# A change to a kernel

A Trainium2 kernel in raw Bass. Each change is traced through the code before it is run; then its result is given, and at the end why.

## The inputs

From the reference program:

~~~python
kernel_name = 'mk_decoder_preln_d1_seqx_r8_ef5d93'
~~~

The reference program's inputs, by name, type and shape:

~~~text
x: float32 [4, 512, 128]
ctx_1024: float32 [4, 77, 128]
L0_attn_Wq: float32 [128, 128]
L0_attn_bq: float32 [128]
L0_attn_Wk: float32 [128, 128]
L0_attn_bk: float32 [128]
L0_attn_Wv: float32 [128, 128]
L0_attn_bv: float32 [128]
L0_attn_Wo: float32 [128, 128]
L0_attn_bo: float32 [128]
L0_attn_rel_key: float32 [256, 8]
L0_xattn_Wq: float32 [128, 128]
L0_xattn_Wk: float32 [128, 128]
L0_xattn_Wv: float32 [128, 128]
L0_xattn_Wp: float32 [128, 128]
L0_xattn_bp: float32 [128]
L0_xattn_ln_g: float32 [8]
L0_xattn_ln_b: float32 [8]
L0_ffn_gate_w: float32 [8, 128]
L0_ffn_lb_bias: float32 [8]
L0_ffn_w1: float32 [8, 128, 128]
L0_ffn_w2: float32 [8, 128, 128]
L0_ffn_cfc: float32 [128, 128]
L0_ffn_cproj: float32 [128, 128]
~~~

## The kernel

This version passes the check below. Parts that the changes do not touch are left out, as marked.

~~~python
from contextlib import ExitStack
import numpy as np
import concourse.bass as bass
from concourse import mybir
F32 = mybir.dt.float32
ALU = mybir.AluOpType
ACT = mybir.ActivationFunctionType
AX_X = mybir.AxisListType.X
B, S, D = 4, 512, 128
H, HD = 16, 8
HQ = 4
M = 77
E = 8
P = 256
T = 128
TB = S // T
QT = 4
QG = 16
HH = H // 2
HALF_ROWS = HH * HD
STEPS = S // QG
BS = T // QG
# ... lines 23 to 27 left out
XW = H * M
# ... lines 29 to 34 left out
def columns(pack):
    at, out = 0, {}
    for name, width in pack:
        out[name] = (at, at + width)
        at += width
    return out, at
def build(nc, x, ctx_in, pack_a, pack_b, rel_base, out):
# ... lines 42 to 47 stand in the diff
        def sem(name):
            return stack.enter_context(nc.semaphore(name))
        pa_sb = sb("pack_a_sb", [128, wide_a])
        pb_sb = sb("pack_b_sb", [128, wide_b])
        ca = {n: pa_sb[:, a:z] for n, (a, z) in cols_a.items()}
        cb = {n: pb_sb[:, a:z] for n, (a, z) in cols_b.items()}
        ident = ca["ident"]
        X = sb("X", [128, B * TB, D])
        stage = sb("stage", [128, TB, D])
        xc = sb("xc", [128, TB, D])
        sq = sb("sq", [128, TB, D])
# ... lines 59 to 72 stand in the diff
        pt_diag = sb("pt_diag", [128, 2, H, T])
        pt_full = [pt_even, pt_odd]
        ctx_k = sb("ctx_k", [M, B * D])
        ctx_v = sb("ctx_v", [M, B * D])
        khT = sb("khT", [128, B * M])
# ... lines 78 to 85 left out
        oT = sb("oT", [128, T])
        rec = sb("rec", [128, T])
        prob_flat = prob[:].rearrange("p a b c -> p (a b c)")
        diag_flat = pt_diag[:].rearrange("p a h i -> p (a h i)")
        stage_flat = stage[:].rearrange("p t d -> p (t d)")
# ... lines 91 to 97 stand in the diff
        for name, rows, width in (("scaled", 128, 1024), ("x_shift0", 128, 512), ("x_shift1", 128, 512), ("ctx", M, 512),
                                  ("ctxT", 128, B * M)):
            names[name] = scratch[0:rows, at:at + width]
            at += width
# ... lines 102 to 110 stand in the diff
        r_sum, r_inv = rt[:, 240:244], rt[:, 244:248]
        r_gt, r_eq = rt[:, 256:512], rt[:, 512:768]
        psS = stack.enter_context(nc.psum_tensor("psS", [128, 4, 512], F32))
        psT = stack.enter_context(nc.psum_tensor("psT", [128, 2, 512], F32))
        psO = stack.enter_context(nc.psum_tensor("psO", [128, 512], F32))
        psM = stack.enter_context(nc.psum_tensor("psM", [128, 512], F32))
# ... lines 117 to 119 left out
        q_stored, out_stored = sem("q_stored"), sem("out_stored")
# ... lines 121 to 124 left out
        vec_step = sem("vec_step")
# ... lines 126 to 128 left out
        bias_added = sem("bias_added")
        transposed = sem("transposed")
        psT_read = [sem("psT_read0"), sem("psT_read1")]
        psT_ready = [sem("psT_ready0"), sem("psT_ready1")]
        q_ready, k_ready = sem("q_ready"), sem("k_ready")
        qT_ready = sem("qT_ready")
        v_ready = sem("v_ready")
        q_blk_ready, q_rel_ready = sem("q_blk_ready"), sem("q_rel_ready")
        scores_ready, max_ready = sem("scores_ready"), sem("max_ready")
        scores_read = sem("scores_read")
        psO_ready, psO_read = sem("psO_ready"), sem("psO_read")
        spread_ready, sums_ready = sem("spread_ready"), sem("sums_ready")
        y_ready, y_added = sem("y_ready"), sem("y_added")
# ... lines 142 to 148 left out
        x_heads_ready, x_heads_read = sem("x_heads_ready"), sem("x_heads_read")
        x_tokens_ready, x_tokens_read = sem("x_tokens_ready"), sem("x_tokens_read")
        x_queries_ready, x_queries_read = sem("x_queries_ready"), sem("x_queries_read")
        x_probe_ready, x_probe_read = sem("x_probe_ready"), sem("x_probe_read")
        x_shift_ready, x_shift_read = sem("x_shift_ready"), sem("x_shift_read")
        xs_ready, xs_exp = sem("xs_ready"), sem("xs_exp")
# ... lines 155 to 168 stand in the diff
        def blocks():
            return list(enumerate(ORDER))
        def width(blk, u):
# ... lines 172 to 176 left out
        def unit_base():
            at, first = 0, {}
# ... lines 179 to 188 left out
        def copies_of(g, u, i):
            blk = ORDER[g % TB]
            js = units(blk)[i]
            bank = psT[:, (first_unit[g, u] + i) % 2, :]
# ... lines 193 to 198 left out
            if js[-1] == blk:
                w, at = width(0, u), 256 * len(whole)
# ... lines 201 to 205 left out
        def probes(f):
            return TB + (f - 1) * 2 * TB if f else 0
# ... lines 208 to 212 left out
        def _(sp):
# ... lines 214 to 225 left out
            for half in range(2):
                for i in range(QT):
                    at = HALF_ROWS * half + HD * i
# ... lines 229 to 233 left out
            def load_queries(b, turns, slots_used):
                q_now = q_dram[bass.ds(b, 1)]
                for n, blk in turns:
                    if slots_used:
                        sp.wait_ge(q_rel_ready, b * TB + n - 1)
                    for half in range(2):
                        for i in range(QT):
                            at = HALF_ROWS * half + HD * i
                            sp.dma_start(q_rep[at:at + HD, n % 2, :, :],
                                         q_now[:, HALF_ROWS * half:HALF_ROWS * (half + 1), (blk + 1) * T:(blk + 2) * T]
                                         .rearrange("o (h d) i -> d (o h) i", d=HD)).then_inc(q_rep_loaded[n % 2], 16)
            store_queries(0)
            sp.wait_ge(q_stored, 16)
            sp.wait_ge(const_ready, 1)
            load_queries(0, blocks()[:2], False)
            with sp.Fori(1, B) as b:
                store_queries(b)
            sp.wait_ge(q_stored, 16 * B)
# ... lines 252 to 265 stand in the diff
            nc.gpsimd.memset(x_max[:], 0.0).then_inc(x_max_cleared, 1)
            def add_bias(b):
                pool.wait_ge(ln_var, b + 1)
                xt = X[:, b * TB:(b + 1) * TB, :]
                nc.gpsimd.tensor_tensor(xt, xt, cb["bo"].unsqueeze(1).to_broadcast([128, TB, D]),
                                        ALU.add).then_inc(bias_added, 1)
# ... lines 272 to 274 left out
            def root_tokens(b):
                pool.wait_ge(ln_var, b + 1)
                root(stat, TB)
# ... lines 278 to 284 left out
            def prepare(f):
                pool.wait_ge(ln_var, B + f + 1)
                xt = X[:, f * TB:(f + 1) * TB, :]
# ... lines 288 to 340 left out
            pool.wait_ge(qT_ready, 1 + ONE)
# ... lines 342 to 344 left out
            def copy_values():
                pool.wait_ge(ctx_v_copied, 1)
                pool.wait_ge(psO_ready, PRO + BLOCKS)
# ... lines 348 to 353 left out
            copy_values()
            mask_keys(2)
            mask_keys(3)
# ... lines 357 to 377 stand in the diff
                    act.wait_ge(psT_ready[half], b + 1 + ONE)
                    if half == 0:
                        act.wait_ge(psO_ready, b + ONE)
                    nc.scalar.activation(xnT[:, half * 256:half * 256 + 256], psT[:, half, 0:256],
                                         ACT.Copy).then_inc(psT_read[half], 1)
                act.wait_ge(k_ready, b + 1)
                nc.scalar.activation(kT[:, b * S:(b + 1) * S], psS[:, 1, :], ACT.Identity,
                                     bias=ca["bk"]).then_inc(scores_read, 1)
# ... lines 386 to 388 left out
            nc.scalar.activation(ctxT, psM[:, 0:B * M], ACT.Copy).then_inc(c_copied, 1)
            project(2)
            act.wait_ge(c_kv, 1)
            nc.scalar.activation(ctx_k[:], psS[0:M, 2, :], ACT.Copy).then_inc(ctx_k_copied, 1)
# ... lines 393 to 410 left out
            def copy_keys(half):
                act.wait_ge(piece_ready, half + 1)
                at = half * 2 * M
# ... lines 414 to 428 left out
            for s in range(ALL_STEPS):
                g, u = divmod(s, BS)
                b, n = divmod(g, TB)
                wide = width(ORDER[n], u)
# ... lines 433 to 456 left out
                    copy_heads_half(b - 2, 0)
                if b > 1 and n == 1 and u == 1:
                    copy_heads_half(b - 2, 1)
# ... lines 460 to 476 stand in the diff
                    act.wait_ge(xs_ready, TB * (f - 1))
                nc.scalar.activation(x_shift[f % 2], psT[:, 1, :], ACT.Copy).then_inc(x_shift_read, 1)
            def copy_heads(f):
                act.wait_ge(x_heads_ready, f - 1)
                nc.scalar.activation(x_qT[:, f, :], psT[:, 0, :], ACT.Identity, scale=cb["ln_g"],
                                     bias=cb["ln_b"]).then_inc(x_heads_read, 1)
            def x_exp(n):
                act.wait_ge(xs_ready, n + 1)
                if n > 1:
                    act.wait_ge(x_weighted, n - 1)
                nc.scalar.activation(x_pT[n % 2], psS[0:M], ACT.Exp).then_inc(xs_exp, 1)
            def copy_out(b):
                act.wait_ge(x_weighted, HQ * (b + 1))
                if b:
                    act.wait_ge(x_y_ready, b)
                nc.scalar.activation(x_sum, psM[:], ACT.Copy).then_inc(x_sums_read, 1)
                nc.scalar.activation(x_oT, psO[:], ACT.Copy).then_inc(x_o_read, 1)
            copy_shift(0)
            for b in range(B):
# ... lines 496 to 500 left out
                x_exp(b * HQ + 1)
                if b == 0:
                    act.wait_ge(x_tokens_ready, 1)
# ... lines 504 to 533 stand in the diff
                def __init__(self):
                    self.base, self.n = 0, 0
                def loop(self, i, start, per):
                    self.base, self.n, self.per = start + i * per, 0, per
                def done(self):
                    assert self.n == self.per, self.n
                def link(self, ins):
                    self.n += 1
                    ins.then_inc(vec_step, 1)
                    dve.wait_ge(vec_step, self.base + self.n)
            c = Chain()
            LN, HN = 8, 8
            v = nc.vector
            def refine(st, groups, i):
                var, guess, t = st[:, 2, 0:groups], st[:, 5, 0:groups], st[:, 1, 0:groups]
                dve.wait_ge(seeded, i + 1)
                c.link(v.scalar_tensor_tensor(out=t, in0=var, scalar=-0.5, in1=guess, op0=ALU.mult, op1=ALU.mult))
                c.link(v.tensor_tensor(t, t, guess, ALU.mult))
                c.link(v.scalar_tensor_tensor(out=st[:, 3, 0:groups], in0=t, scalar=1.5, in1=guess,
                                              op0=ALU.add, op1=ALU.mult))
            def ln_mean(b):
                xt = X[:, bass.ds(b * TB, TB), :]
                c.link(v.reduce_sum(stat[:, 0, 0:TB], xt, AX_X))
                c.link(v.tensor_scalar(stat[:, 4, 0:TB], stat[:, 0, 0:TB], 1.0 / D, None, ALU.mult))
            def ln_subtract(b):
                xt = X[:, bass.ds(b * TB, TB), :]
                c.link(v.tensor_tensor(xc[:], xt, stat[:, 4, 0:TB].unsqueeze(2).to_broadcast([128, TB, D]),
                                       ALU.subtract))
            def ln_centre(b):
                ln_mean(b)
                ln_subtract(b)
            def ln_square():
                c.link(v.tensor_tensor(sq[:], xc[:], xc[:], ALU.mult))
            def ln_variance():
                ln_square()
                ln_sum()
            def ln_sum():
                c.link(v.reduce_sum(stat[:, 1, 0:TB], sq[:], AX_X))
                v.tensor_scalar(stat[:, 2, 0:TB], stat[:, 1, 0:TB], 1.0 / D, EPS,
                                ALU.mult, ALU.add).then_inc(ln_var, 1)
            def ln_scale(seeds, stage_used=None):
                refine(stat, TB, seeds)
                if stage_used is not None:
                    dve.wait_ge(psT_ready[1], stage_used)
                ln_multiply()
            def ln_multiply():
                v.tensor_tensor(stage[:], xc[:], stat[:, 3, 0:TB].unsqueeze(2).to_broadcast([128, TB, D]),
                                ALU.mult).then_inc(ln_done, 1)
# ... lines 582 to 598 left out
            def head_sum(sq_, st, groups):
                c.link(v.reduce_sum(st[:, 1, 0:groups], heads(sq_), AX_X))
                v.tensor_scalar(st[:, 2, 0:groups], st[:, 1, 0:groups], 1.0 / HD, EPS,
                                ALU.mult, ALU.add).then_inc(hn_var, 1)
            def head_scale(dst, xc_, st, parts, groups, seeds):
                refine(st, groups, seeds)
                head_multiply(dst, xc_, st, parts, groups)
            def head_multiply(dst, xc_, st, parts, groups):
                v.tensor_tensor(heads(dst), heads(xc_),
                                st[:, 3, 0:groups].unsqueeze(2).to_broadcast([parts, groups, HD]),
# ... lines 609 to 615 stand in the diff
                            ALU.subtract).then_inc(rel0_ready, 1)
            def project_q(b):
                dve.wait_ge(q_ready, b + 1)
                v.tensor_scalar(qT[:, b * S:(b + 1) * S], psS[:, 0, :], ca["bq"], SCALE,
                                ALU.add, ALU.mult).then_inc(qT_ready, 1)
            def project_v(b):
                dve.wait_ge(psO_ready, b + 1 + ONE)
                v.tensor_tensor(V[:, b * TB:(b + 1) * TB, :, :].rearrange("p t h d -> p t (h d)"),
                                psO[:].rearrange("p (t f) -> p t f", t=TB),
                                ca["bv"].unsqueeze(1).to_broadcast([128, TB, D]), ALU.add).then_inc(psO_read, 1)
# ... lines 626 to 643 left out
            def add_y(k, tile):
                dve.wait_ge(y_ready, k + 1)
                xt = X[:, bass.ds(tile, 1), :].rearrange("p o d -> p (o d)")
# ... lines 647 to 670 left out
            for s in range(ALL_STEPS):
                g, u = divmod(s, BS)
                wide = width(ORDER[g % TB], u)
# ... lines 674 to 714 left out
                if f >= 0 and n == 3 and u == 5:
                    head_sum(sq_flat, stat, TB * H)
                if f >= 1 and n == 0 and u == 4:
# ... lines 718 to 723 stand in the diff
                                psS[:, :, 0:XG * M].rearrange("p g (h j) -> p g h j", h=XG),
                                AX_X, ALU.max, negate=True).then_inc(x_probe_read, 1)
            def x_max_half(f, j):
                t, pair = divmod(j, 2)
                dve.wait_ge(x_probe_ready, probes(f) + j + 1)
                if j == 0:
                    dve.wait_ge(x_shift_ready, f)
                v.tensor_reduce(x_max[:, t * T:t * T + T].rearrange("p (g c) -> p g c", c=XG * HD)
# ... lines 732 to 745 stand in the diff
                dve.wait_ge(bias_added, B + b + 1)
                xt = X[:, b * TB:(b + 1) * TB, :]
                v.tensor_tensor(xt, y.rearrange("p (t d) -> p t d", t=TB), xt, ALU.add).then_inc(x_added, 1)
# ... lines 749 to 754 left out
            finish(BLOCKS - 1)
            x_max_all(1)
# ... lines 757 to 763 stand in the diff
            head_multiply(stage_flat, xc_flat, stat, 128, TB * H)
            x_max_half(1, 0)
            dve.wait_ge(y_added, BLOCKS + ONE)
            for b in range(B):
                more = b + 1 < B
                if more:
                    x_max_half(b + 1, 1)
                if b == 0:
                    ln_centre(B - 1)
# ... lines 773 to 784 stand in the diff
                    x_inverse(b - 1, 1)
                if more:
                    x_max_half(b + 1, 4)
                if b:
                    x_scale(b - 1)
                if b == 0:
# ... lines 791 to 805 stand in the diff
                    head_subtract(stage_flat, xc_flat, stat, 128, TB * H)
                if more:
                    x_max_half(b + 1, 7)
# ... lines 809 to 886 stand in the diff
                for half in range(2):
                    pe.wait_ge(psT_read[half], b + ONE)
                    for i in range(2):
                        ins = nc.tensor.transpose(psT[:, half, i * T:i * T + T], stage[:, 2 * half + i, :], ident)
                    ins.then_inc(psT_ready[half], 1)
                for half in range(2):
                    pe.wait_ge(psT_read[half], b + 1 + ONE)
                pe.wait_ge(qT_ready, b + ONE)
                mm(psS[:, 0, :], ca["wq"], xnT[:], start=True, stop=True).then_inc(q_ready, 1)
                pe.wait_ge(scores_read, b + ONE)
                mm(psS[:, 1, :], ca["wk"], xnT[:], start=True, stop=True).then_inc(k_ready, 1)
                pe.wait_ge(psO_read, b + ONE)
                for t in range(TB):
                    ins = mm(psO[:, t * D:t * D + D], xnT[:, t * T:t * T + T], ca["wv"], start=True, stop=True)
                ins.then_inc(psO_ready, 1)
# ... lines 902 to 917 left out
            def attend(i, parts):
                mine = [parts(quadrant * HQ + i) for quadrant in range(4)]
# ... lines 920 to 935 left out
            def scores(s):
# ... lines 937 to 939 left out
                wide = width(blk, u)
# ... lines 941 to 1019 left out
            def queries_piece(f, half):
                pe.wait_ge(piece_read, piece_at(f, 2 + half))
                for i in range(2):
                    at = (2 * half + i) * T
                    ins = mm(psM[:, 256 + i * D:256 + i * D + D], xnT[:, at:at + T], cb["xwq"], start=True, stop=True)
                ins.then_inc(piece_ready, 1)
            def heads_piece(f, half):
                pe.wait_ge(hn_done, f + 2)
                pe.wait_ge(piece_read, piece_at(f, 4 + half))
                for i in range(2):
                    at = (2 * half + i) * T
# ... lines 1031 to 1087 left out
            def front_experts(b, to):
                pe.wait_ge(ln_done, 2 * B + b + 1)
                for t in range(TB):
                    ins = nc.tensor.transpose(to[:, t * T:t * T + T], stage[:, t, :], ident)
                ins.then_inc(transposed, 1)
# ... lines 1093 to 1100 stand in the diff
                    pe.wait_ge(x_key_ready, f + 1)
                pe.wait_ge(x_probe_read, probes(f) + j)
                for i in range(2):
# ... lines 1104 to 1108 left out
            def x_shift_of(f):
                pe.wait_ge(x_probe_read, probes(f + 1))
# ... lines 1111 to 1147 left out
            def x_project(b, y):
                pe.wait_ge(x_o_scaled, b + 1)
                for t in range(TB):
                    ins = mm(y[:, t * D:t * D + D], x_oT[:, t * T:t * T + T], cb["xwp"], start=True, stop=True)
                ins.then_inc(x_y_ready, 1)
# ... lines 1153 to 1161 left out
            for b in range(B):
                more = b + 1 < B
# ... lines 1164 to 1181 left out
                if b == 0:
                    pe.wait_ge(x_probe_read, probes(b + 1) + 5)
                    pe.wait_ge(ln_done, 2 * B)
                    for t in range(TB):
                        ins = nc.tensor.transpose(psT[:, 0, t * T:t * T + T], stage[:, t, :], ident)
                    ins.then_inc(x_tokens_ready, 1)
# ... lines 1188 to 1199 stand in the diff
                    x_probe_half(b + 1, 6)
                    pe.wait_ge(x_probe_read, probes(b + 1) + 7)
                if b == 0:
# ... lines 1203 to 1213 stand in the diff
                        pe.wait_ge(x_queries_read, 1)
                    if b:
                        pe.wait_ge(x_added, b)
                    x_probe_half(b + 1, 7)
                x_weigh(b * HQ + 2)
                if more:
                    x_shift_of(b + 1)
# ... lines 1221 to 1259 stand in the diff
    for name, w in spec:
        a = parts[name]
        out[0:a.shape[0], at:at + w] = a
        at += w
    return out
def kernel(**inputs):
# ... lines 1266 to 1270 left out
    part = np.arange(128)
# ... lines 1272 to 1276 left out
    for half in range(2):
        query_mask[HALF_ROWS * half + QT * HD:HALF_ROWS * half + QT * HD + QT] = np.eye(QT)
    before = np.broadcast_to((np.arange(E)[None, :] < np.arange(E)[:, None]).astype(np.float32).reshape(1, -1),
# ... lines 1280 to 1287 left out
    for half in range(2):
# ... lines 1289 to 1313 left out
~~~

## The check

Each version is built for the chip and then run in the instruction-level simulator with its race detector on. The run must end, and the outputs must be finite and agree with the reference within bounds. A version can fail by a data race, a semaphore race, a deadlock, NaN or inf, wrong values, a read of memory that it has not written, or a refusal by the build. The simulator fills memory that was never written with NaN and refuses most reads of bytes that still belong to an earlier tile.

## Change 1, to the kernel above

~~~diff
--- before.py
+++ after.py
@@ -42,6 +42,7 @@
     cols_a, wide_a = columns(PACK_A)
     cols_b, wide_b = columns(PACK_B)
     q_dram = nc.dram_tensor("q_scratch", (B, D, T + S), F32, kind="Internal").ap()
+    w_dram = nc.dram_tensor("w_scratch", (B, E * S), F32, kind="Internal").ap()
     with ExitStack() as stack:
         def sb(name, shape):
             return stack.enter_context(nc.sbuf_tensor(name, shape, F32))
@@ -59,14 +60,15 @@
         xnT = sb("xnT", [128, S])
         stat = sb("stat", [128, 6, TB * H])
         qT = sb("qT", [128, B * S])
-        kT = sb("kT", [128, B * S])
-        V = sb("V", [128, B * TB, H, HD])
+        k_v = sb("k_v", [128, 2, B * S])
+        kT = k_v[:, 0, :]
+        V = k_v[:, 1, :].rearrange("p (t h d) -> p t h d", h=H, d=HD)
         V_now = sb("V_now", [128, TB, H, HQ * HD])
         rel0 = sb("rel0", [HD, P])
         rel = sb("rel_shifted", [128, RW])
         q_rep = sb("q_rep", [128, 2, HH, T])
-        q_blk = sb("q_blk", [128, 2, T, HH])
-        q_rel = sb("q_rel", [128, 2, T, HH])
+        q_both = sb("q_both", [128, 2, 2, T, HH])
+        q_blk, q_rel = q_both[:, 0], q_both[:, 1]
         prob = sb("prob", [128, 4, 2, S])
         pt_even = sb("pt_even", [128, 3, H, T])
         pt_odd = sb("pt_odd", [128, 1, H, T])
@@ -91,7 +93,7 @@
         x_pT = [prob_flat[0:M, i * XG * S:(i + 1) * XG * S].rearrange("p (g i) -> p g i", g=XG) for i in range(2)]
         x_key = [a.rearrange("p (h j) -> p h j", h=H) for a in
                  (x_key0[:], q_rep[:].rearrange("p a b c -> p (a b c)")[:, 0:XW],
-                  q_blk[:].rearrange("p a b c -> p (a b c)")[:, 0:XW], q_rel[:].rearrange("p a b c -> p (a b c)")[:, 0:XW])]
+                  q_blk.rearrange("p a b c -> p (a b c)")[:, 0:XW], q_rel.rearrange("p a b c -> p (a b c)")[:, 0:XW])]
         x_sum, x_oT = diag_flat[:, 0:S], diag_flat[:, S:2 * S]
         scratch = pt_even[:].rearrange("p a b c -> p (a b c)")
         names, at = {}, 0
@@ -102,9 +104,12 @@
         ctxT = names["ctxT"]
         x_shift = [names["x_shift0"], names["x_shift1"]]
         ctx_sb = names["ctx"].rearrange("p (b d) -> p b d", b=B)
-        xnT_next = qT[:, 0:S]
-        relu = prob_flat[:, 0:1024].rearrange("p (a b) -> p a b", a=2)
-        hidden = prob_flat[:, 1024:2048].rearrange("p (a b) -> p a b", a=2)
+        xn_of = [qT[:, b * S:(b + 1) * S] for b in range(B)]
+        relu = prob_flat[:, 0:3 * S].rearrange("p (a b) -> p a b", a=3)
+        hidden = prob_flat[:, 3 * S:6 * S].rearrange("p (a b) -> p a b", a=3)
+        w_all = [a.rearrange("p (e i) -> p e i", e=E) for a in
+                 (k_v[:].rearrange("p a b -> p (a b)"), q_both[:].rearrange("p a b c d -> p (a b c d)"))]
+        wT = xnT[0:TB * E, 0:T]
         rt = scratch[:, 5120:6144]
         r_exp, r_z, r_rank, r_sel = (rt[:, 32 * i:32 * i + 32] for i in range(4))
         r_sig, r_w, r_we = (rt[:, 32 * i:32 * i + 32] for i in range(4, 7))
@@ -155,14 +160,24 @@
         x_weighted, x_sums_read, x_o_read = sem("x_weighted"), sem("x_sums_read"), sem("x_o_read")
         x_rec_ready, x_o_scaled = sem("x_rec_ready"), sem("x_o_scaled")
         x_y_ready, x_added = sem("x_y_ready"), sem("x_added")
-        xn_copied, xn_moved = sem("xn_copied"), sem("xn_moved")
-        g_ready, g_exp, we_ready = sem("g_ready"), sem("g_exp"), sem("we_ready")
-        h_ready, h_relu, h_sq, e_ready, e_added = sem("h_ready"), sem("h_relu"), sem("h_sq"), sem("e_ready"), sem("e_added")
+        xn_copied = sem("xn_copied")
+        g_ready, g_exp, g_read, we_ready = sem("g_ready"), sem("g_exp"), sem("g_read"), sem("we_ready")
+        wT_ready, wT_copied, w_stored = sem("wT_ready"), sem("wT_copied"), sem("w_stored")
+        w_loaded = [sem("w_loaded%d" % c) for c in range(E // 2)]
+        h_ready, h_relu, h_sq, h_weighed = sem("h_ready"), sem("h_relu"), sem("h_sq"), sem("h_weighed")
+        e_ready, e_added = sem("e_ready"), sem("e_added")
         ONE = 1
         KEYS_AT = 11
         KEYS_SCALED = 19
         PRO = 1 + B
         UNITS = 48
+        TURNS = E + 1
+        ALL_TURNS = B * TURNS
+        def expert_of(i):
+            return (i - 1) % TURNS
+        def weighed_until(k):
+            b, i = divmod(k, TURNS)
+            return b * E + i
         BLOCKS = B * TB
         ALL_STEPS = B * STEPS
         ORDER = [TB - 2, 1, TB - 1, 0]
@@ -252,14 +267,33 @@
             load_queries(0, blocks()[2:], True)
             with sp.Fori(1, B) as b:
                 load_queries(b, blocks(), True)
-            with sp.Fori(0, B) as b:
-                sp.wait_ge(e_added, (b + 1) * (E + 1) + ONE)
-                sp.dma_start(out[bass.ds(b, 1)].rearrange("o (t p) d -> p (o t) d", p=T),
-                             X[:, bass.ds(b * TB, TB), :]).then_inc(out_stored, 16)
+            def spread_weights(b):
+                sp.wait_ge(wT_copied, b + 1)
+                sp.dma_start(w_dram[b].rearrange("(r i) -> r i", i=T), wT).then_inc(w_stored, 16)
+                sp.wait_ge(w_stored, 16 * (b + 1))
+                if b == 0:
+                    sp.wait_ge(scores_ready, ALL_STEPS)
+                    sp.wait_ge(v_ready, B)
+                if b == 1:
+                    sp.wait_ge(xs_ready, B * HQ)
+                if b > 1:
+                    sp.wait_ge(h_weighed, (b - 1) * E)
+                for c in range(E // 2):
+                    sp.dma_start(w_all[b % 2][:, 2 * c:2 * c + 2, :].rearrange("p e i -> p (e i)"),
+                                 w_dram[b:b + 1, 2 * c * S:(2 * c + 2) * S].to_broadcast([128, 2 * S])
+                                 ).then_inc(w_loaded[c], 16)
+            def store_tokens(b):
+                sp.wait_ge(e_added, b + 1)
+                sp.dma_start(out[b].rearrange("(t p) d -> p t d", p=T), X[:, b * TB:(b + 1) * TB, :]).then_inc(out_stored, 16)
+            spread_weights(0)
+            spread_weights(1)
+            for b in range(B):
+                store_tokens(b)
+                if b + 2 < B:
+                    spread_weights(b + 2)
             sp.wait_ge(out_stored, 16 * B)
         @block.gpsimd
         def _(pool):
-            pool.sem_inc(h_sq, ONE)
             nc.gpsimd.memset(q_rep[:], 1.0).then_inc(const_ready, 1)
             nc.gpsimd.memset(V_now[:], 0.0).then_inc(const_ready, 1)
             nc.gpsimd.memset(pt_diag[:], 0.0).then_inc(const_ready, 1)
@@ -357,21 +391,11 @@
             root_tokens(2 * B - 1)
             prepare(B - 1)
             root_heads(B - 1)
-            root_tokens(2 * B)
-            def experts(b, more):
-                for e in range(E + 1):
-                    pool.wait_ge(h_relu, b * (E + 1) + e + 1 + ONE)
-                    pool.wait_ge(e_ready, b * (E + 1) + max(e - 1, 0) + ONE)
-                    nc.gpsimd.tensor_tensor(hidden[:, e % 2], relu[:, e % 2], relu[:, e % 2],
-                                            ALU.mult).then_inc(h_sq, 1)
-                    if e == 3 and more:
-                        root_tokens(b + 2 * B + 1)
-            with pool.Fori(0, B - 1) as b:
-                experts(b, True)
-            experts(B - 1, False)
+            for b in range(B):
+                root_tokens(2 * B + b)
         @block.scalar
         def _(act):
-            for started in (*psT_read, scores_read, h_relu):
+            for started in (*psT_read, scores_read):
                 act.sem_inc(started, ONE)
             def project(b):
                 for half in range(2):
@@ -460,17 +484,19 @@
             copy_units(ALL_STEPS - 2)
             copy_units(ALL_STEPS - 1)
             copy_inverses(BLOCKS - 1)
-            def copy_tokens(b):
+            def copy_front(b, bank):
                 act.wait_ge(transposed, b + 1)
-                nc.scalar.activation(xnT_next, psO[:], ACT.Copy).then_inc(xn_copied, 1)
-            def copy_tokens_first():
-                act.wait_ge(transposed, 1)
-                nc.scalar.activation(xnT_next, psT[:, 0, :], ACT.Copy).then_inc(xn_copied, 1)
-            def move_tokens(b, logits):
-                act.wait_ge(xn_copied, b + 1)
-                nc.scalar.activation(xnT[:], xnT_next, ACT.Copy).then_inc(xn_moved, 1)
+                nc.scalar.activation(xn_of[b], bank, ACT.Copy).then_inc(xn_copied, 1)
+            def exp_gate(b, logits):
                 act.wait_ge(g_ready, b + 1)
+                if b:
+                    act.wait_ge(we_ready, 2 * b)
                 nc.scalar.activation(r_exp, logits, ACT.Exp, scale=-1.0).then_inc(g_exp, 1)
+            def copy_weights(b, bank):
+                act.wait_ge(wT_ready, b + 1)
+                if b:
+                    act.wait_ge(w_stored, 16 * b)
+                nc.scalar.activation(wT, bank, ACT.Copy).then_inc(wT_copied, 1)
             def copy_shift(f):
                 act.wait_ge(x_shift_ready, f + 1)
                 if f > 1:
@@ -504,30 +530,56 @@
                     nc.scalar.activation(xnT[:], psT[:, 0, :], ACT.Copy).then_inc(x_tokens_read, 1)
                 if b == 1:
                     copy_heads(3)
+                if b == 2:
+                    copy_front(0, psT[:, 0, :])
+                if b == 3:
+                    copy_weights(0, psT[0:TB * E, 1, 0:T])
                 x_exp(b * HQ + 2)
                 if b == 0:
                     act.wait_ge(x_queries_ready, 1)
                     nc.scalar.activation(stage_flat, psT[:, 0, :], ACT.Copy).then_inc(x_queries_read, 1)
                 if b == B - 1:
-                    copy_tokens_first()
+                    copy_front(1, psT[:, 1, :])
                 x_exp(b * HQ + 3)
-                if b == B - 1:
-                    move_tokens(0, psT[:, 1, 0:TB * E])
                 if b + 1 < B:
                     copy_shift(b + 1)
+                if b == B - 2:
+                    exp_gate(0, psT[:, 0, 0:TB * E])
+            exp_gate(1, psT[:, 1, 0:TB * E])
             copy_out(B - 1)
-            def experts(b, more):
-                for e in range(E + 1):
-                    act.wait_ge(h_ready, b * (E + 1) + e + 1)
-                    act.wait_ge(h_sq, b * (E + 1) + max(e - 1, 0) + ONE)
-                    nc.scalar.activation(relu[:, e % 2], psS[:, e % 4, :], ACT.Relu).then_inc(h_relu, 1)
-                    if e == 7 and more:
-                        copy_tokens(b + 1)
-                if more:
-                    move_tokens(b + 1, psM[:, 0:TB * E])
-            with act.Fori(0, B - 1) as b:
-                experts(b, True)
-            experts(B - 1, False)
+            def rectify(k):
+                act.wait_ge(h_ready, k + 1)
+                if k > 2:
+                    act.wait_ge(h_sq, k - 2)
+                    act.wait_ge(h_weighed, weighed_until(k - 3))
+                nc.scalar.activation(relu[:, k % 3], psS[:, k % 4, :], ACT.Relu).then_inc(h_relu, 1)
+            def square(k):
+                act.wait_ge(h_relu, k + 1)
+                shared = k % TURNS == 0
+                if shared and k > 2:
+                    act.wait_ge(e_ready, k - 2)
+                place = hidden if shared else relu
+                nc.scalar.activation(place[:, k % 3], relu[:, k % 3], ACT.Square).then_inc(h_sq, 1)
+            rectify(0)
+            for k in range(ALL_TURNS):
+                b, i = divmod(k, TURNS)
+                if k + 1 < ALL_TURNS:
+                    rectify(k + 1)
+                square(k)
+                if b == 0 and i == 1:
+                    copy_weights(1, psM[0:TB * E, 0:T])
+                if b == 0 and i == 5:
+                    copy_front(2, psM[:])
+                if b == 0 and i == 7:
+                    exp_gate(2, psM[:, 0:TB * E])
+                if b == 1 and i == 4:
+                    copy_weights(2, psM[0:TB * E, T:2 * T])
+                if b == 1 and i == 8:
+                    copy_front(3, psO[:])
+                if b == 2 and i == 0:
+                    exp_gate(3, psM[:, 0:TB * E])
+                if b == 2 and i == 5:
+                    copy_weights(3, psM[0:TB * E, T:2 * T])
         @block.vector
         def _(dve):
             class Chain:
@@ -609,7 +661,7 @@
                                 ALU.mult).then_inc(hn_done, 1)
             def heads(ap):
                 return ap.rearrange("p (g d) -> p g d", d=HD)
-            for started in (qT_ready, psO_read, y_added, e_added):
+            for started in (qT_ready, psO_read, y_added):
                 dve.sem_inc(started, ONE)
             dve.wait_ge(a_loaded, 16)
             v.tensor_scalar(rel0[:], ca["rel"][0:HD, :], ca["rel"][0:HD, 0:1], None,
@@ -718,6 +770,46 @@
                     refine(stat, TB * H, B + 2 * f)
                 if f >= 1 and n == 0 and u == 5:
                     head_multiply(stage_flat, xc_flat, stat, 128, TB * H)
+            def front_scale(b):
+                refine(stat, TB, 3 * B + 1 + b)
+                if b:
+                    dve.wait_ge(transposed, b)
+                else:
+                    dve.wait_ge(x_heads_ready, 2)
+                ln_multiply()
+            def route(b, logits):
+                route_ranks(b, logits)
+                route_weights(b)
+            def route_ranks(b, logits):
+                dve.wait_ge(g_exp, b + 1)
+                v.tensor_tensor(r_z.rearrange("p (t e) -> p t e", t=TB),
+                                logits.rearrange("p (t e) -> p t e", t=TB),
+                                cb["lb"].unsqueeze(1).to_broadcast([128, TB, E]), ALU.add).then_inc(g_read, 1)
+                dve.wait_ge(g_read, b + 1)
+                mine = r_z.unsqueeze(2).to_broadcast([128, TB * E, E])
+                other = r_z.rearrange("p (t e) -> p t e", t=TB).unsqueeze(2).to_broadcast([128, TB, E, E])
+                mine4 = mine.rearrange("p (t e) f -> p t e f", t=TB)
+                c.link(v.tensor_tensor(r_gt.rearrange("p (t e f) -> p t e f", t=TB, e=E), mine4, other, ALU.is_lt))
+                c.link(v.tensor_tensor(r_eq.rearrange("p (t e f) -> p t e f", t=TB, e=E), mine4, other, ALU.is_equal))
+                before = cb["before"].unsqueeze(1).to_broadcast([128, TB, E * E])
+                eq = r_eq.rearrange("p (t f) -> p t f", t=TB)
+                c.link(v.tensor_tensor(eq, eq, before, ALU.mult))
+                c.link(v.tensor_tensor(r_gt, r_gt, r_eq, ALU.add))
+                c.link(v.reduce_sum(r_rank, r_gt.rearrange("p (g f) -> p g f", f=E), AX_X))
+            def route_weights(b):
+                c.link(v.tensor_scalar(r_sig, r_exp, 1.0, None, ALU.add))
+                c.link(v.reciprocal(r_sig, r_sig))
+                c.link(v.scalar_tensor_tensor(out=r_w, in0=r_rank, scalar=2.0, in1=r_sig,
+                                              op0=ALU.is_lt, op1=ALU.mult))
+                w3 = r_w.rearrange("p (t e) -> p t e", t=TB)
+                c.link(v.reduce_sum(r_sum, w3, AX_X))
+                c.link(v.tensor_scalar(r_sum, r_sum, 1e-6, None, ALU.add))
+                v.reciprocal(r_inv, r_sum).then_inc(we_ready, 1)
+                dve.wait_ge(we_ready, 2 * b + 1)
+                if b:
+                    dve.wait_ge(wT_ready, b)
+                v.tensor_tensor(r_we.rearrange("p (e t) -> p t e", t=TB), w3,
+                                r_inv.unsqueeze(2).to_broadcast([128, TB, E]), ALU.mult).then_inc(we_ready, 1)
             def x_max_all(t):
                 dve.wait_ge(x_probe_ready, t + 1)
                 v.tensor_reduce(x_max[:, t * T:t * T + T].rearrange("p (g c) -> p g c", c=XG * HD)[:, :, 0:XG],
@@ -732,14 +824,15 @@
                                 [:, 2 * pair:2 * pair + 2, 0:XG],
                                 psT[:, :, 0:XG * M].rearrange("p g (h j) -> p g h j", h=XG),
                                 AX_X, ALU.max, negate=True).then_inc(x_probe_read, 1)
-            def x_inverse(b, half):
-                if half == 0:
+            def x_inverse(b, part, parts=2):
+                if part == 0:
                     dve.wait_ge(x_sums_read, b + 1)
-                at = half * (S // 2)
-                v.reciprocal(x_sum[:, at:at + S // 2], x_sum[:, at:at + S // 2]).then_inc(x_rec_ready, 1)
-            def x_scale(b):
+                wide = S // parts
+                mine = x_sum[:, part * wide:(part + 1) * wide]
+                v.reciprocal(mine, mine).then_inc(x_rec_ready, 1)
+            def x_scale(b, parts=2):
                 dve.wait_ge(x_o_read, b + 1)
-                dve.wait_ge(x_rec_ready, 2 * b + 2)
+                dve.wait_ge(x_rec_ready, 2 * b + parts)
                 v.tensor_tensor(x_oT, x_oT, x_sum, ALU.mult).then_inc(x_o_scaled, 1)
             def x_add(b, y):
                 dve.wait_ge(x_y_ready, b + 1)
@@ -757,7 +850,7 @@
             add_y(BLOCKS - 1, tile_of(BLOCKS - 1))
             c.done()
             START = LN * B + BLOCKS + HN + (B - 1) * LN + (B - 1) * HN - 3
-            c.loop(0, START, 3 + LN + HN + LN)
+            c.loop(0, START, 0)
             x_max_all(2)
             x_max_all(3)
             refine(stat, TB * H, B + 2 * (B - 1))
@@ -773,12 +866,19 @@
                 if b == 1:
                     refine(stat, TB * H, B + 2 * B)
                     head_multiply(stage_flat, xc_flat, stat, 128, TB * H)
+                if b >= 2:
+                    ln_variance()
+                if b == 3:
+                    route(0, psT[:, 0, 0:TB * E])
+                    front_scale(1)
                 if more:
                     x_max_half(b + 1, 2)
                 if b:
                     x_inverse(b - 1, 0)
                 if b == 0:
                     ln_variance()
+                if b == 2:
+                    front_scale(0)
                 if more:
                     x_max_half(b + 1, 3)
                 if b:
@@ -791,15 +891,11 @@
                     refine(stat, TB, B - 1 + 2 * B)
                     dve.wait_ge(x_heads_ready, 1)
                     ln_multiply()
-                if b == 2:
-                    ln_centre(0)
                 if more:
                     x_max_half(b + 1, 5)
                     x_max_half(b + 1, 6)
                 if b:
                     x_add(b - 1, psT[:, 0, :])
-                if b == 2:
-                    ln_variance()
                 if b == 0:
                     dve.wait_ge(x_queries_read, 1)
                     head_mean(stage_flat, stat, TB * H)
@@ -809,78 +905,62 @@
                 if b == 0:
                     head_square(xc_flat, sq_flat)
                     head_sum(sq_flat, stat, TB * H)
-                if b == 2:
-                    ln_scale(3 * B + 1)
+                if b:
+                    dve.wait_ge(x_added, b)
+                    ln_centre(b - 1)
                 if b + 2 < B:
                     x_max_half(b + 2, 0)
-            c.done()
-            START += 3 + LN + HN + LN
-            def route(b, logits):
-                dve.wait_ge(g_exp, b + 1)
-                c.link(v.tensor_tensor(r_z.rearrange("p (t e) -> p t e", t=TB),
-                                       logits.rearrange("p (t e) -> p t e", t=TB),
-                                       cb["lb"].unsqueeze(1).to_broadcast([128, TB, E]), ALU.add))
-                mine = r_z.unsqueeze(2).to_broadcast([128, TB * E, E])
-                other = r_z.rearrange("p (t e) -> p t e", t=TB).unsqueeze(2).to_broadcast([128, TB, E, E])
-                mine4 = mine.rearrange("p (t e) f -> p t e f", t=TB)
-                c.link(v.tensor_tensor(r_gt.rearrange("p (t e f) -> p t e f", t=TB, e=E), mine4, other, ALU.is_lt))
-                c.link(v.tensor_tensor(r_eq.rearrange("p (t e f) -> p t e f", t=TB, e=E), mine4, other, ALU.is_equal))
-                before = cb["before"].unsqueeze(1).to_broadcast([128, TB, E * E])
-                eq = r_eq.rearrange("p (t f) -> p t f", t=TB)
-                c.link(v.tensor_tensor(eq, eq, before, ALU.mult))
-                c.link(v.tensor_tensor(r_gt, r_gt, r_eq, ALU.add))
-                c.link(v.reduce_sum(r_rank, r_gt.rearrange("p (g f) -> p g f", f=E), AX_X))
-                c.link(v.tensor_scalar(r_sig, r_exp, 1.0, None, ALU.add))
-                c.link(v.reciprocal(r_sig, r_sig))
-                c.link(v.scalar_tensor_tensor(out=r_w, in0=r_rank, scalar=2.0, in1=r_sig,
-                                              op0=ALU.is_lt, op1=ALU.mult))
-                w3 = r_w.rearrange("p (t e) -> p t e", t=TB)
-                c.link(v.reduce_sum(r_sum, w3, AX_X))
-                c.link(v.tensor_scalar(r_sum, r_sum, 1e-6, None, ALU.add))
-                v.reciprocal(r_inv, r_sum).then_inc(we_ready, 1)
-                dve.wait_ge(we_ready, 2 * b + 1)
-                v.tensor_tensor(r_we.rearrange("p (t e) -> p t e", t=TB), w3,
-                                r_inv.unsqueeze(2).to_broadcast([128, TB, E]), ALU.mult).then_inc(we_ready, 1)
-            def experts(b, more):
-                dve.wait_ge(we_ready, 2 * b + 2)
-                for e in range(E + 1):
-                    dve.wait_ge(e_ready, b * (E + 1) + e + 1 + ONE)
-                    dve.wait_ge(e_added, b * (E + 1) + e + ONE)
-                    if e == E:
-                        xt = X[:, bass.ds(b * TB, TB), :]
-                        v.tensor_tensor(xt, psT[:, e % 2, :].rearrange("p (t d) -> p t d", t=TB), xt,
-                                        ALU.add).then_inc(e_added, 1)
-                        continue
-                    for t in range(TB):
-                        xt = X[:, bass.ds(b * TB + t, 1), :].rearrange("p o d -> p (o d)")
-                        ins = v.scalar_tensor_tensor(out=xt, in0=psT[:, e % 2, t * T:t * T + T],
-                                                     scalar=r_we[:, t * E + e:t * E + e + 1], in1=xt,
-                                                     op0=ALU.mult, op1=ALU.add)
-                    ins.then_inc(e_added, 1)
-                    if e == 0 and more:
-                        ln_centre(b + 1)
-                    if e == 1 and more:
-                        ln_variance()
-                    if e == 4 and more:
-                        ln_scale(b + 3 * B + 2)
-                if more:
-                    route(b + 1, psM[:, 0:TB * E])
-            c.loop(0, START, 11)
-            route(0, psT[:, 1, 0:TB * E])
-            c.done()
-            x_inverse(B - 1, 0)
-            x_inverse(B - 1, 1)
-            x_scale(B - 1)
-            x_add(B - 1, psO[:])
-            with dve.Fori(0, B - 1) as b:
-                c.loop(b, START + 11, LN + 11)
-                experts(b, True)
-                c.done()
-            experts(B - 1, False)
+            ln_variance()
+            route(1, psT[:, 1, 0:TB * E])
+            def weigh(k):
+                b, i = divmod(k, TURNS)
+                e = expert_of(i)
+                dve.wait_ge(w_loaded[e // 2], 16 * (b + 1))
+                dve.wait_ge(h_sq, k + 1)
+                if k > 2:
+                    dve.wait_ge(e_ready, k - 2)
+                v.tensor_tensor(hidden[:, k % 3], relu[:, k % 3], w_all[b % 2][:, e, :], ALU.mult).then_inc(h_weighed, 1)
+            for b in range(B):
+                if b == 0:
+                    x_inverse(B - 1, 0, 4)
+                    x_inverse(B - 1, 1, 4)
+                if b == 1:
+                    route_ranks(2, psM[:, 0:TB * E])
+                for i in range(1, TURNS):
+                    weigh(b * TURNS + i)
+                    if b == 0 and i == 1:
+                        x_inverse(B - 1, 2, 4)
+                    if b == 0 and i == 2:
+                        x_inverse(B - 1, 3, 4)
+                        x_scale(B - 1, 4)
+                    if b == 0 and i == 3:
+                        front_scale(2)
+                    if b == 0 and i == 6:
+                        x_add(B - 1, psO[:])
+                    if b == 1 and i == 1:
+                        route_weights(2)
+                    if b == 1 and i == 2:
+                        dve.wait_ge(x_added, B)
+                        ln_mean(3)
+                    if b == 1 and i == 3:
+                        ln_subtract(3)
+                    if b == 1 and i == 4:
+                        ln_square()
+                    if b == 1 and i == 5:
+                        ln_sum()
+                    if b == 1 and i == 6:
+                        front_scale(3)
+                    if b == 2 and i == 2:
+                        route_ranks(3, psM[:, 0:TB * E])
+                    if b == 2 and i == 3:
+                        route_weights(3)
+                dve.wait_ge(e_ready, (b + 1) * TURNS)
+                xt = X[:, b * TB:(b + 1) * TB, :]
+                v.tensor_tensor(xt, psT[:, b % 2, :].rearrange("p (t d) -> p t d", t=TB), xt, ALU.add).then_inc(e_added, 1)
         @block.tensor
         def _(pe):
             mm = nc.tensor.matmul
-            for started in (*psT_ready, psO_ready, e_ready):
+            for started in (*psT_ready, psO_ready):
                 pe.sem_inc(started, ONE)
             def project(b):
                 pe.wait_ge(ln_done, b + 1)
@@ -1093,8 +1173,11 @@
             def gate(b, to):
                 pe.wait_ge(xn_copied, b + 1)
                 for t in range(TB):
-                    ins = mm(to[:, t * E:t * E + E], xnT_next[:, t * T:t * T + T], cb["gate"], start=True, stop=True)
+                    ins = mm(to[:, t * E:t * E + E], xn_of[b][:, t * T:t * T + T], cb["gate"], start=True, stop=True)
                 ins.then_inc(g_ready, 1)
+            def transpose_routes(b, to):
+                pe.wait_ge(we_ready, 2 * b + 2)
+                nc.tensor.transpose(to, r_we, ident).then_inc(wT_ready, 1)
             def x_probe_half(f, j):
                 t, pair = divmod(j, 2)
                 if j == 0:
@@ -1188,12 +1271,19 @@
                 if b == 1:
                     pe.wait_ge(x_probe_read, probes(b + 1) + 5)
                     x_heads(3)
+                if b == 2:
+                    pe.wait_ge(x_probe_read, probes(b + 1) + 5)
+                    front_experts(0, psT[:, 0, :])
+                if b == 3:
+                    transpose_routes(0, psT[0:TB * E, 1, 0:T])
                 x_scores(b * HQ + 2)
                 if more:
                     if b == 0:
                         pe.wait_ge(x_tokens_read, 1)
                     if b == 1:
                         pe.wait_ge(x_heads_read, 2)
+                    if b == 2:
+                        pe.wait_ge(xn_copied, 1)
                     x_probe_half(b + 1, 5)
                 x_weigh(b * HQ + 1)
                 if more:
@@ -1203,11 +1293,12 @@
                     for t in range(TB):
                         ins = mm(psT[:, 0, t * D:t * D + D], xnT[:, t * T:t * T + T], cb["xwq"], start=True, stop=True)
                     ins.then_inc(x_queries_ready, 1)
+                if b == B - 1:
+                    pe.wait_ge(wT_copied, 1)
+                    front_experts(1, psT[:, 1, :])
+                    pe.wait_ge(g_read, 1)
                 if b:
                     x_project(b - 1, psT[:, 0, :])
-                if b == B - 1:
-                    pe.wait_ge(x_added, B - 1)
-                    front_experts(0, psT[:, 0, :])
                 x_scores(b * HQ + 3)
                 if more:
                     if b == 0:
@@ -1221,39 +1312,65 @@
                 if b + 2 < B:
                     pe.wait_ge(x_shift_read, b + 2)
                     x_probe_half(b + 2, 0)
+                if b == B - 2:
+                    gate(0, psT[:, 0, :])
                 if b == B - 1:
-                    gate(0, psT[:, 1, :])
+                    gate(1, psT[:, 1, :])
             x_weigh(B * HQ - 1)
-            def experts(b, more):
-                def up(e):
-                    pe.wait_ge(h_relu, b * (E + 1) + max(e - 3, 0) + ONE)
-                    mm(psS[:, e % 4, :], cb["w1"][:, e * D:e * D + D], xnT[:], start=True, stop=True)\
-                        .then_inc(h_ready, 1)
-                pe.wait_ge(xn_moved, b + 1)
-                up(0)
-                up(1)
-                for e in range(E + 1):
-                    if e + 2 < E + 1:
-                        up(e + 2)
-                    pe.wait_ge(h_sq, b * (E + 1) + e + 1 + ONE)
-                    pe.wait_ge(e_added, b * (E + 1) + max(e - 1, 0) + ONE)
-                    for t in range(TB):
-                        ins = mm(psT[:, e % 2, t * D:t * D + D], hidden[:, e % 2, t * T:t * T + T],
-                                 cb["w2"][:, e * D:e * D + D], start=True, stop=True)
-                    ins.then_inc(e_ready, 1)
-                    if e == 5 and more:
-                        front_experts(b + 1, psO)
-                    if e == 6 and more:
-                        pe.wait_ge(we_ready, 2 * b + 2)
-                        gate(b + 1, psM)
+            def up(k):
+                b, i = divmod(k, TURNS)
+                e = expert_of(i)
+                if i == 0:
+                    pe.wait_ge(xn_copied, b + 1)
+                if k > 3:
+                    pe.wait_ge(h_relu, k - 3)
+                mm(psS[:, k % 4, :], cb["w1"][:, e * D:e * D + D], xn_of[b], start=True, stop=True).then_inc(h_ready, 1)
+            def down(k):
+                b, i = divmod(k, TURNS)
+                e = expert_of(i)
+                if i:
+                    pe.wait_ge(h_weighed, weighed_until(k))
+                else:
+                    pe.wait_ge(h_sq, k + 1)
+                if i == 0 and b == 0:
+                    pe.wait_ge(x_added, B - 1)
+                if i == 0 and b == 1:
+                    pe.wait_ge(g_read, 2)
+                if i == 0 and b > 1:
+                    pe.wait_ge(e_added, b - 1)
+                for t in range(TB):
+                    ins = mm(psT[:, b % 2, t * D:t * D + D], hidden[:, k % 3, t * T:t * T + T],
+                             cb["w2"][:, e * D:e * D + D], start=(i == 0 and t == 0), stop=(i == TURNS - 1 and t == TB - 1))
+                ins.then_inc(e_ready, 1)
             pe.wait_ge(xs_exp, B * HQ)
-            pe.wait_ge(we_ready, 2)
-            pe.wait_ge(x_o_read, B)
-            x_project(B - 1, psO)
-            pe.wait_ge(x_added, B)
-            with pe.Fori(0, B - 1) as b:
-                experts(b, True)
-            experts(B - 1, False)
+            AHEAD = 3
+            for k in range(AHEAD):
+                up(k)
+            for k in range(ALL_TURNS):
+                b, i = divmod(k, TURNS)
+                if k + AHEAD < ALL_TURNS:
+                    up(k + AHEAD)
+                if b == 0 and i == 1:
+                    pe.wait_ge(x_sums_read, B)
+                    transpose_routes(1, psM[0:TB * E, 0:T])
+                if b == 0 and i == 4:
+                    x_project(B - 1, psO)
+                if b == 0 and i == 5:
+                    pe.wait_ge(wT_copied, 2)
+                    front_experts(2, psM)
+                if b == 0 and i == 7:
+                    gate(2, psM)
+                if b == 1 and i == 4:
+                    transpose_routes(2, psM[0:TB * E, T:2 * T])
+                if b == 1 and i == 8:
+                    pe.wait_ge(x_added, B)
+                    front_experts(3, psO)
+                if b == 2 and i == 0:
+                    pe.wait_ge(wT_copied, 3)
+                    gate(3, psM)
+                if b == 2 and i == 5:
+                    transpose_routes(3, psM[0:TB * E, T:2 * T])
+                down(k)
 def pack(parts, spec):
     width = sum(w for _, w in spec)
     out, at = np.zeros((128, width), np.float32), 0
~~~

### Trace

1. The diff in order.
 - New DRAM `w_dram`. `kT`/`V` become views of `k_v`, and `q_blk`/`q_rel` become views of `q_both`.
 - `xn_of[b]` lies in `qT`; `relu` and `hidden` get three slots in `prob_flat`; `w_all` has two slots; `wT` lies in `xnT`.
 - Semaphores: `xn_moved` goes; `g_read`, `wT_*`, `w_stored`, four `w_loaded` and `h_weighed` come.
 - SP gains `spread_weights` and `store_tokens`. Pool loses squaring and keeps `root_tokens`.
 - ACT gains `copy_front`, `exp_gate`, `copy_weights`, `rectify`, `square`.
 - DVE gains `front_scale`, a split `route`, and `weigh`; the last batch's reciprocals go in quarters.
 - PE accumulates nine experts per batch in `psT[:, b % 2]` and interleaves `transpose_routes`, `front_experts`, `gate`.

2. Sizes. `k_v` is 2 x 2048 = 4096 columns per partition, which is E*S = 8*512. `q_both` is 2*2*128*8 = 4096. `q_blk` is [128, 2, 128, 8] = 2048 columns, so `[:, 0:XW]` with XW = 1232 fits. SBUF does not grow.

3. Does the weight layout fit? `r_we` is stored as (e t), so its transpose has row e*4+t. It lands in `w_dram[b]` at e*512 + t*128 + i, which is `w_all[..][:, e, token]`. `expert_of(0)` = -1 % 9 = 8, the shared expert; `expert_of(1)` = 0. The indices agree.

4. Accumulation. `start=(i == 0 and t == 0)` clears bank b%2 on all quadrants. By the Trainium skill's PSUM page, t = 1..3 of i = 0 then overwrite and later experts add. Could another write enter the bank meanwhile? During batch 0, psT bank 0 has no other PE target, since the interleaved work goes to psM and psO. Before `down(0)`, `x_added` 3 covers the `x_add(2)` read. Before `down(9)`, `g_read` 2 follows `g_exp` 2, covering both readers of bank 1. `down(18)` waits `e_added` 1 and `down(27)` waits 2. Closed.

5. Slots. `rectify(3)` waits `h_sq` 1 and `h_weighed` `weighed_until(0)` = 0; `rectify(4)` waits `h_weighed` 1. `rectify(12)` waits `weighed_until(9)` = 8. Each covers readers of relu slot k%3. `weigh(4)` waits `e_ready` 2, so `down(1)` has read hidden[1]. `square(9)` waits `e_ready` 7. The final `weigh(35)` waits `e_ready` 33. `hidden` overlaps `x_pT[1]`; `up(0)` follows `x_weigh(15)` on PE, whose matmuls complete in order, and every hidden write depends on `h_ready`. Closed.

6. psT in the cross phase. `front_experts(0, psT0)` waits probe reads +5; the next probe waits `xn_copied` 1. `gate(0, psT0)` follows `x_shift_of(3)`, which waits all probe reads. `transpose_routes(0)` into bank 1 waits `we_ready` 2, which needs `g_exp` 1, placed after `copy_shift(3)` on ACT. `front_experts(1)` waits `wT_copied` 1, and `x_project(2, psT0)` follows `g_read` 1. Ordered.

7. psM and psO. `transpose_routes(1)` waits `x_sums_read` 4. `front_experts(2, psM)` waits `wT_copied` 2. `gate(2)` waits `xn_copied` 3. `transpose_routes(2)` waits `we_ready` 6, after both logits reads. `front_experts(3, psO)` waits `x_added` 4, and `gate(3)` waits `wT_copied` 3. Closed.

8. Stage and statistics. `front_scale(0)` waits `x_heads_ready` 2; later ones wait `transposed` b. The seed number 3B+1+b gives `seeded` >= 14 for b = 0, the same as the old `ln_scale(3 * B + 1)`, and Pool runs `root_tokens(8..11)` in the same order. The chain stays at base START and counts on; no Fori follows it. Quarters: 2*3 + 4 = 10 increments of `x_rec_ready`, right.

9. Deadlock? PE at k=5 needs `ln_done` 11, given by DVE after `weigh(3)`, which needs only `h_sq` 4. DVE after `weigh(6)` waits for `x_y_ready` 4, issued by PE at k=4 once `x_o_scaled` is given after `weigh(2)`. ACT at k=7 waits `g_ready` 3, which PE issues before `down(7)`. DVE `route_ranks(2)` waits `g_exp` 3, from ACT at k=7. SP `spread_weights(2)` waits `e_added` 1 first and then `wT_copied` 3, given by ACT at k=13, needing nothing of batch 2's weights. No cycle.

10. DMA destinations. Slot 0 (`k_v`) waits `scores_ready` and `v_ready`; slot 1 (`q_both`) waits `xs_ready` 16; slot reuse at b = 2 waits `h_weighed` 8, at b = 3 it waits 16. `w_dram` reads follow `w_stored`. `wT` overwrite waits `w_stored` 16*b. The data side holds.

11. `w_loaded`. Each `w_loaded[c]` gets +16 from batch 0 and +16 from batch 1, and DVE waits `wait_ge(w_loaded[e // 2], 16 * (b + 1))`. Is batch 1's DMA issued only after batch 0's has landed? SP waits `wT_copied` 2, `w_stored` 32 and `xs_ready` 16, never `w_loaded`. `wT_copied` 2 comes from ACT after `square(1)`, which needs `h_relu` 2. Its source `wT_ready` 2 comes from PE after `down(0)`, and `down(0)` is the shared expert, needing `h_sq` 1 and `x_added` 3. `we_ready` 4 comes from DVE `route(1)`, which runs before any `weigh`. So nothing in that chain has passed a wait on `w_loaded`.

12. Hence both DMAs on `w_loaded[0]`, and certainly on `w_loaded[3]` (first waited at `weigh(7)`), may be in flight together. The DMA page of the Trainium skill states that two in-flight DMAs sharing one semaphore can let a wait pass before the first has fully landed, and that issue on one queue is not completion order. The wait for 16 can be met by, say, 10 increments of batch 0 and 6 of batch 1.

13. Do later batches repeat it? `spread_weights(2)` is gated by `wT_copied` 3, after ACT's `rectify(14)`, which waits `weighed_until(11)` = 10: experts 0 and 1 of batch 1, so only `w_loaded[0]`. `h_weighed` 8 and `e_added` 1 concern batch 0. Batch 1's waits on `w_loaded[1..3]` for 32 are unordered with batch 2's increments. Same finding.

14. Weighing. Values, banks, slots and progress close. The unordered increments on `w_loaded` exist whenever batch 1's spread is issued, independent of actual timing, if the detector does not take one queue's DMAs as ordered. The early read of `k_v` behind the mixed count would be its consequence. The forecast is a semaphore race on `w_loaded`, the remaining doubt being how the detector treats DMAs of one issuing queue.

Verdict before the run: it fails with a semaphore race (chance of passing: 36 in 100).

### Result

The version passed the check. It also gave the right result on a Trainium2 chip.

## Why change 1 passed

A near version failed with a data race:

~~~text
RaceCondition: Single-core race (core 0)
READ(X) without proper synchronization with prior op WRITE(X) which is DVE instruction #564, but this READ is only synchronized with DVE instructions through #563.
Prior Instruction I-2664 : DVE TensorTensor wait:S[bias_added]>=7 out=[dt.float32@X_set+1024:[[2048, 128], [1, 512]]] in=[dt.float32@psT_set:[[1024, 128], [1, 512]], dt.float32@X_set+1024:[[2048, 128], [1, 512]]] op=AluOpType.add  update:S[x_added]++1
Current Instruction I-2665 : DVE TensorReduce out=[dt.float32@stat_set:[[384, 128], [1, 4]]] in=[dt.float32@X_set+1024:[[2048, 128], [128, 4], [1, 128]]] op=AluOpType.add axis=AxisListType.X  update:S[vec_step]++1
~~~

From that version to this one:

~~~diff
--- before.py
+++ after.py
@@ -907,4 +907,5 @@
                     head_sum(sq_flat, stat, TB * H)
                 if b:
+                    dve.wait_ge(x_added, b)
                     ln_centre(b - 1)
                 if b + 2 < B:
@@ -940,4 +941,5 @@
                         route_weights(2)
                     if b == 1 and i == 2:
+                        dve.wait_ge(x_added, B)
                         ln_mean(3)
                     if b == 1 and i == 3:
@@ -1339,5 +1341,5 @@
                 for t in range(TB):
                     ins = mm(psT[:, b % 2, t * D:t * D + D], hidden[:, k % 3, t * T:t * T + T],
-                             cb["w2"][:, e * D:e * D + D], start=(i == 0), stop=(i == TURNS - 1))
+                             cb["w2"][:, e * D:e * D + D], start=(i == 0 and t == 0), stop=(i == TURNS - 1 and t == TB - 1))
                 ins.then_inc(e_ready, 1)
             pe.wait_ge(xs_exp, B * HQ)
~~~

The easiest place to break is a DVE read of `X` behind a DVE write. In the near version `x_add(2)` wrote `X` at offset 1024 with `x_added` and wait `bias_added` >= 7, and `ln_centre(2)` read it at b = 3: I-2664 and I-2665. The message gives the rule: the read was synchronized only through DVE #563. The VectorE page agrees that queue order and DRAIN do not make a same-engine read-after-write safe. `dve.wait_ge(x_added, b)`, at 3, covers it.

At b = 1 and 2 `x_max_half(b + 1, 7)` stands between write and read. PE issues that probe after `pe.wait_ge(x_added, b)`, so the order arrived through PE. At b = 3 `more` is false and that path is gone. `dve.wait_ge(x_added, B)` before `ln_mean(3)` names the write of `x_add(3)` directly. Waits on later DVE work, such as those in `route_ranks(2)`, already stand between the two, and its removal alone was not run.

The feared sharing of `w_loaded` has a likely closing order. Between two rounds of loads SP stores `wT` and waits `w_stored` at 16 * (b + 1). The store has 32 rows, so k is likely 16, and the DMA page says each engine's increment lands only after all its earlier writes, across queues. How the checker models this is not shown.

The trace in hindsight. The forecast was wrong. Step 11 listed `w_stored` 32 among SP's waits, then counted only waits on `w_loaded` as evidence that batch 0 had landed. It did not ask what a full `w_stored` implies. `w_dram[b].rearrange("(r i) -> r i", i=T)` has 32 rows, which 16 divides, and the store is issued behind the loads on SP. Step 12 cited the page on shared semaphores but not its strongly ordered increment; its mixed count of 10 and 6 assumed both rounds in flight. Step 13 repeated this, although `spread_weights(2)` has its own store and wait in between. It also stopped too early at `w_loaded[0]`: PE issues `transpose_routes(2)` after `down(12)`, which waits `h_weighed` 11, and `weigh(12)` has waited `w_loaded[1]` 32, so `w_loaded[1]` is ordered as well.

No step visited `x_add` followed by `ln_centre` or `ln_mean`, the place the near version's run exposes. The missing `x_max_half` at b = 3 was visible from `if more:`.

Step 9 also says `weigh(3)` needs only `h_sq` 4; it also waits `w_loaded[1]` 16 and `e_ready` 1. No cycle follows from that.

To carry over. When work moves behind a same-engine write, check the last loop trip, where a conditional neighbour that carried the order may vanish. Before calling two DMAs on one semaphore concurrent, check whether a waited DMA issued between them on the same queue uses all 16 engines.
